# A change to a kernel

A Trainium2 kernel in raw Bass. Each change is traced through the code before it is run; then its result is given, and at the end why.

## The inputs

The reference program's inputs, by name, type and shape:

~~~text
x: float32 [32, 112, 512]
ctx_2048: float32 [32, 375, 512]
mask_BxS2_ik0: int32 [32, 375]
L0_attn_qkv: float32 [512, 1536]
L0_attn_o_proj: float32 [512, 512]
L0_attn_gamma: float32 [512]
L0_attn_beta: float32 [512]
L0_xattn_Wq: float32 [512, 512]
L0_xattn_bq: float32 [512]
L0_xattn_Wk: float32 [512, 512]
L0_xattn_bk: float32 [512]
L0_xattn_Wv: float32 [512, 512]
L0_xattn_bv: float32 [512]
L0_xattn_Wo: float32 [512, 512]
L0_xattn_bo: float32 [512]
L0_xattn_ln_gamma: float32 [512]
L0_xattn_ln_beta: float32 [512]
L0_xattn_residual_scale: float32 []
L0_ffn_w1: float32 [2048, 512]
L0_ffn_b1: float32 [2048]
L0_ffn_w2: float32 [512, 2048]
L0_ffn_b2: float32 [512]
~~~

## The kernel

This version passes the check below. Parts that the changes do not touch are left out, as marked.

~~~python
from contextlib import ExitStack
import concourse.bass as bass
from concourse import mybir
F32 = mybir.dt.float32
F32R = mybir.dt.float32r
BF16 = mybir.dt.bfloat16
I32 = mybir.dt.int32
ALU = mybir.AluOpType
ACT = mybir.ActivationFunctionType
AX_X = mybir.AxisListType.X
AX_XY = mybir.AxisListType.XY
B, S, D = 32, 112, 512
T = 375
TP = 376
P = 128
C = D // P
GB = 4
NG = B // GB
GT = GB * S
# ... lines 20 to 23 left out
HID = 2048
M = HID // P
EPS = 1e-5
QMAX = 127.0
QEPS = 1e-8
ROUND = 12582912.0
E50 = 5.184705528587072e21
EM50 = 1.9287498479639178e-22
XSCALE = float(HD) ** -0.5
ASCALE = float(D) ** -0.5
RES = 4
UT = 2
PASSES = ((0, 0), (0, 1), (1, 0))
LEFT = {}
def wait(eng, sem, value):
    if isinstance(value, int) and value <= 0:
        return
    eng.wait_ge(sem, value)
# ... lines 42 to 51 left out
class Names:
    def __init__(self, nc, ctx, tag):
        self.nc, self.ctx, self.tag = nc, ctx, tag
    def sb(self, name, shape, dt=F32):
        return self.ctx.enter_context(self.nc.sbuf_tensor(f"{self.tag}_{name}", shape, dt))
    def banks(self, name, n, dt=F32, width=512):
        return [self.ctx.enter_context(self.nc.psum_tensor(f"{self.tag}_{name}{i}", [P, width], dt)) for i in range(n)]
    def sem(self, name):
        if self.tag == "sa":
            LEFT.setdefault("counts", []).append(self.nc.alloc_semaphore(name=f"{self.tag}_{name}"))
            return LEFT["counts"][-1]
        return self.ctx.enter_context(self.nc.semaphore(f"{self.tag}_{name}"))
def row(ap, n=S):
    return ap.rearrange("(a d) -> a d", a=1).broadcast_to([n, ap.shape[0]])
def self_attention(nc, x, wqT, wkT, wvT, wo, gamma, beta, xwq, xbq, w1, w2, xw, ctxT, tokens, wraw, wA, wZ, wQ, w1q, w2q, sw1, sw2, x1_d, q_d):
# ... lines 67 to 71 left out
    LEFT.update(w1q=w1q, w2q=w2q, stays=stays, cx=[t[:, :, 0:TP] for t in xn], wo=(qraw, xw[2]), x1_out=x1_out, q_out=q_out, qb=qb)
    with ExitStack() as ctx:
# ... lines 74 to 94 left out
        st, mv, ve, rstd = (n.sb("st", [S, GB, 6]), n.sb("mv", [S, GB, 2]), n.sb("ve", [S, GB]), n.sb("rstd", [S, GB]))
# ... lines 96 to 104 left out
        stat, ve_ok, rstd_ok, xhat_ok = n.sem("stat"), n.sem("ve_ok"), n.sem("rstd_ok"), n.sem("xhat_ok")
# ... lines 106 to 122 left out
        LAST = NG - 1
# ... lines 124 to 129 left out
        def pieces(g):
            lo = g * GT % D
# ... lines 132 to 140 left out
        def _(sp):
# ... lines 142 to 153 left out
            def rows(g):
                sp.dma_start(own[g % 2][:, 0:tiles(g), :], x_t[:, tile0(g):tile0(g) + tiles(g), :]).then_inc(r_in[g % 2], 16)
# ... lines 156 to 255 left out
        def _(act):
# ... lines 257 to 260 left out
            def queries(g, chunks=range(C)):
                for c in chunks:
# ... lines 263 to 265 left out
                    bank = query_bank(g, c)
# ... lines 267 to 279 left out
            def turned(g):
                for c in range(C):
# ... lines 282 to 285 left out
                    nc.scalar.activation(xnT[:, c, :], bX[c][:, 0:GT], ACT.Identity,
                                         bias=bet[:, c:c + 1], scale=gam[:, c:c + 1]).then_inc(xnT_ok, 1)
            def mixed(g):
                for c in range(C):
                    act.wait_ge(ut_done, 4 * g + c + 1)
                    nc.scalar.activation(gT[:, c, :], bX[c][:, 0:GT], ACT.Identity,
                                         bias=bet[:, c:c + 1], scale=gam[:, c:c + 1]).then_inc(u32_ok, 1)
                    for at, size, to in pieces(g):
                        high = nc.scalar.activation(u[0][:, c, to:to + size], bX[c][:, at:at + size], ACT.Identity,
                                                    bias=bet[:, c:c + 1], scale=gam[:, c:c + 1])
# ... lines 296 to 339 left out
        def _(dve):
# ... lines 341 to 345 left out
            def statistics(g):
                if g == 0:
                    dve.wait_ge(x0_in, 16)
                else:
                    dve.wait_ge(x_in[g % 2], 16 * ((g + 1) // 2))
                for j in range(GB):
                    nc.vector.bn_stats(st[:, j, :], xh[g % 2][:, j, :]).then_inc(stat, 1)
                dve.wait_ge(stat, 8 * g + 4)
                dve.sem_inc(agg_go)
                for j in range(GB):
                    nc.vector.bn_aggr(mv[:, j, :], st[:, j, :]).then_inc(stat, 1)
                dve.wait_ge(stat, 8 * g + 8)
                nc.vector.tensor_scalar(ve[:], mv[:, :, 1], EPS, None, ALU.add).then_inc(ve_ok, 1)
# ... lines 359 to 399 left out
            def unit(g):
                par, pair = g % 2, g // 2
                nch = C if par == 0 else 1
                scale = sw1[:, pair * C:pair * C + C] if par == 0 else sw2[:, pair:pair + 1]
                tile = unit_rows(g)
                line = tile[:].rearrange("p c d -> p (c d)")
                rows = tile[:] if par == 0 else line
# ... lines 407 to 430 left out
            def split(g):
                wait(dve, g_done, 4 * g)
                for c in range(C):
# ... lines 434 to 436 left out
                    nc.vector.tensor_tensor(xn[1][:, c, :], xnT[:, c, :], xn[0][:, c, :].bitcast(F32),
                                            ALU.subtract).then_inc(xlo_ok, 1)
            def body(g):
# ... lines 440 to 449 left out
                if g == LAST:
                    dve.wait_ge(g_done, 4 * NG)
# ... lines 452 to 456 left out
                nc.vector.tensor_tensor(sc[:].rearrange("p b s -> p (b s)"), bS[0:S, 0:GT],
                                        causal[:].rearrange("p b s -> p (b s)"), ALU.add).then_inc(sc_ok, 1)
# ... lines 459 to 461 left out
                nc.vector.tensor_scalar(nbias[:], nmax[:], -ASCALE, None, ALU.mult).then_inc(nb_ok, 1)
# ... lines 463 to 467 left out
                for j in range(GB):
                    nc.vector.tensor_scalar(pr[:, j, :], pr[:, j, :], rinv[:, j:j + 1], None, ALU.mult).then_inc(pn_ok, 1)
# ... lines 470 to 515 left out
        def _(pe):
# ... lines 517 to 595 left out
            def body(g):
# ... lines 597 to 613 left out
                for part in (range(C - 1), range(C - 1, C)):
                    pe.wait_ge(g_ok, 4 * g + part[-1] + 1)
# ... lines 616 to 642 left out
            idle = xnT[:, 0, 0:D // 2].bitcast(BF16)
# ... lines 644 to 665 left out
def cross_attention(nc, ctxT, maskT, craw, w, bk, bv, bo, ln_gamma, ln_beta, rscale, x1_d, q_d, x2_d, x2_first, amax):
    later = ExitStack()
    x2_out = [later.enter_context(nc.semaphore(f"left_x2_out{p}")) for p in range(2)]
    LEFT.update(later=later, x2_out=x2_out)
    with ExitStack() as ctx:
        n = Names(nc, ctx, "xa")
        NT = B * S // P
# ... lines 673 to 678 left out
        identb, w1q, w2q = n.sb("identb", [P, P], BF16), LEFT["w1q"], LEFT["w2q"]
# ... lines 680 to 688 left out
        CR = 2
# ... lines 690 to 692 left out
        st, mv, ve, rstd, rr = n.sb("st", [P, 6]), n.sb("mv", [P, 2]), n.sb("ve", [P, 1]), n.sb("rstd", [P, 1]), n.sb("rr", [P, 1])
        ve2, rstd2, ve3, rstd3 = (n.sb(k, [P, 1]) for k in ("ve2", "rstd2", "ve3", "rstd3"))
        rows, top = n.sb("rows", [P, NT]), n.sb("top", [P, 1])
# ... lines 696 to 704 left out
        o_done, dl_ok, st_ok, mv_ok, ve_ok, rstd_ok, rr_ok = n.sem("o_done"), n.sem("dl_ok"), n.sem("st_ok"), n.sem("mv_ok"), n.sem("ve_ok"), n.sem("rstd_ok"), n.sem("rr_ok")
        x1b_ok, y_ok, y2_ok, st2_ok, mv2_ok, ve2_ok, rstd2_ok = n.sem("x1b_ok"), n.sem("y_ok"), n.sem("y2_ok"), n.sem("st2_ok"), n.sem("mv2_ok"), n.sem("ve2_ok"), n.sem("rstd2_ok")
# ... lines 707 to 722 left out
        def pieces(b):
            lo = b * S % (CR * P)
# ... lines 725 to 741 left out
        def _(sp):
# ... lines 743 to 755 left out
            sp.wait_ge(x1_out, 16 * NG)
            sp.dma_start(wraw_o[:], xwo).then_inc(wo_in, 16)
            sp.wait_ge(q_out, 16 * (NG + 1))
# ... lines 759 to 776 left out
        def _(pool):
            nc.gpsimd.memset(half[:], -0.5).then_inc(const_ok, 1)
            nc.gpsimd.memset(ones[:], 1.0).then_inc(const_ok, 1)
            pool.wait_ge(q_out, 16 * (NG + 1))
# ... lines 781 to 786 left out
            def x1_beta(t):
# ... lines 788 to 790 left out
                nc.gpsimd.tensor_tensor(x1[t % 2][:], x1[t % 2][:], bet[:], ALU.add).then_inc(x1b_ok, 1)
            def norm(t):
                pool.wait_ge(ve_ok, t + 1)
                nc.gpsimd.tensor_tensor(rstd[:], ve[:], half[:], ALU.pow).then_inc(rstd_ok, 1)
# ... lines 795 to 797 left out
            def body(b, par, pair):
                tail = tile_of(b - 1)
                for h in range(C):
                    if not (last(b) and h >= 2):
                        pool.wait_ge(pr_ok, 12 * b + 3 * h + 3)
                        wait(pool, ps_ok, 4 * b + h)
                        nc.gpsimd.tensor_tensor(psum01[:], third(h, 0), third(h, 1), ALU.add).then_inc(p01_ok, 1)
# ... lines 805 to 807 left out
                        nc.gpsimd.tensor_tensor(psum[:, :, value_columns(h)], psum01[:], third(h, 2), ALU.add).then_inc(ps_ok, 1)
# ... lines 809 to 820 left out
        def _(act):
# ... lines 822 to 827 left out
            def keys(b, m):
                act.wait_ge(k_done, 4 * b + m + 1)
                nc.scalar.activation(kf[:, m, :], bKV[0][:, 0:TP], ACT.Identity, bias=bkt[:, m:m + 1]).then_inc(k_ok, 1)
# ... lines 831 to 835 left out
            def attended_high(h):
                lo = (B - 1) * S % (CR * P)
                act.wait_ge(at_ok, 2 * (B - 1) + 1)
                act.wait_ge(o_done, NT - CR)
                nc.scalar.activation(cT[0][:, h, lo:lo + S], at[:, value_columns(h)], ACT.Identity, bias=bvt[:, h:h + 1]).then_inc(cthi_ok, 1)
# ... lines 841 to 845 left out
            def probabilities(b, block):
                act.wait_ge(sc_done, 3 * b + block + 1)
                for h, t, size, slot in score_pieces[block]:
# ... lines 849 to 851 left out
                    nc.scalar.activation(pr[h][:, :, t * S:(t + size) * S], bSC[0:TW, :, slot * S:(slot + size) * S], ACT.Exp,
                                         scale=XSCALE).then_inc(exp_ok, 1)
# ... lines 854 to 873 left out
            for i, ints, bank in w2_blocks:
                act.wait_ge(w2_turn, i + 1)
                nc.scalar.copy(ints, bank.rearrange("p (m o) -> p m o", m=M2)).then_inc(w2_ok, 1)
        @block.vector
        def _(dve):
            def split_low(b, par):
                dve.wait_ge(chi_ok, b)
                nc.vector.tensor_tensor(cx[par][1], craw, cx[par][0].bitcast(F32), ALU.subtract).then_inc(clo_ok, 1)
# ... lines 882 to 884 left out
            nc.vector.tensor_scalar(keep[:], keep[:], 0.5, E50, ALU.is_gt, ALU.mult).then_inc(top_ok, 1)
# ... lines 886 to 889 left out
            nc.vector.tensor_tensor(rs2[:], rs[:], rs[:], ALU.mult).then_inc(top_ok, 1)
            dve.wait_ge(top_ok, 5)
            def output_weights(c):
# ... lines 893 to 895 left out
                nc.vector.tensor_tensor(w["o"][1][:, c, :], wraw_o[:, c, :], w["o"][0][:, c, :].bitcast(F32), ALU.subtract).then_inc(wo_ok, 1)
            def high_part(b, h, at=at):
                for lo, size, to in pieces(b):
                    hi = nc.vector.tensor_scalar(cT[0][:, h, to:to + size], at[:, h % 2 * S + lo:h % 2 * S + lo + size], bvt[:, h:h + 1], None, ALU.add)
                hi.then_inc(cthi_ok, 1)
            def low_part(b, h, at=at):
                dve.wait_ge(cthi_ok, 4 * b + h + 1)
                for lo, size, to in pieces(b):
                    low = nc.vector.scalar_tensor_tensor(out=cT[1][:, h, to:to + size], in0=at[:, h % 2 * S + lo:h % 2 * S + lo + size],
                                                         scalar=bvt[:, h:h + 1], in1=cT[0][:, h, to:to + size].bitcast(F32),
                                                         op0=ALU.add, op1=ALU.subtract)
                low.then_inc(ctlo_ok, 1)
            def attended(b, p):
                q, bank = 2 * b + p, bPV[p]
                if first(b) and p == 0:
                    dve.wait_ge(q_out, 16 * (NG + 1))
                dve.wait_ge(sum_done, q + 1)
                nc.vector.reciprocal(rinv, bank[:, 2 * S:4 * S]).then_inc(ri_ok, 1)
                dve.wait_ge(ri_ok, q + 1)
                nc.vector.tensor_tensor(at, bank[:, 0:2 * S], rinv, ALU.mult).then_inc(at_ok, 1)
# ... lines 916 to 922 left out
            def attended_last():
# ... lines 924 to 927 left out
                def rest(h):
                    own = rinv[:, value_columns(h)]
                    dve.wait_ge(ri_ok, q + h)
                    nc.vector.tensor_tensor(own, pair_bank(B - 1, h)[:, value_columns(h)], own, ALU.mult).then_inc(at_ok, 1)
# ... lines 932 to 937 left out
                nc.vector.tensor_tensor(at, bPV[0][:, 0:2 * S], rinv, ALU.mult).then_inc(at_ok, 1)
# ... lines 939 to 945 left out
            def biased_norm1(t, st, mv):
                o = bKV[1][:, 0:D]
                dve.wait_ge(o_done, t + 1)
                nc.vector.bn_stats(st[:], o).then_inc(st_ok, 1)
                dve.wait_ge(st_ok, t + 1)
                dve.sem_inc(agg_go)
                nc.vector.bn_aggr(mv[:], st[:]).then_inc(mv_ok, 1)
                dve.wait_ge(mv_ok, t + 1)
                nc.vector.tensor_scalar(ve[:], mv[:, 1:2], rs2[:, 0:1], EPS, ALU.mult, ALU.add).then_inc(ve_ok, 1)
                dve.wait_ge(y2_ok, t)
                nc.vector.scalar_tensor_tensor(out=dl, in0=o, scalar=mv[:, 0:1], in1=gam[:], op0=ALU.subtract,
                                               op1=ALU.mult).then_inc(y_ok, 1)
            def result_sum(t):
                dve.wait_ge(rstd_ok, t + 1)
                nc.vector.tensor_tensor(rr[:], rstd[:], rs[:], ALU.mult).then_inc(rr_ok, 1)
                dve.wait_ge(rr_ok, t + 1)
                dve.wait_ge(y_ok, t + 1)
                dve.wait_ge(x1b_ok, t + 1)
                nc.vector.scalar_tensor_tensor(out=x1[t % 2][:], in0=dl, scalar=rr[:, 0:1], in1=x1[t % 2][:], op0=ALU.mult,
                                               op1=ALU.add).then_inc(y2_ok, 1)
            def result_moments(t, mv, ve2):
                dve.wait_ge(y2_ok, t + 1)
                nc.vector.bn_stats(st[:], x1[t % 2][:]).then_inc(st2_ok, 1)
                dve.wait_ge(st2_ok, t + 1)
                dve.sem_inc(agg_go)
                nc.vector.bn_aggr(mv[:], st[:]).then_inc(mv2_ok, 1)
                dve.wait_ge(mv2_ok, t + 1)
                nc.vector.tensor_scalar(ve2[:], mv[:, 1:2], EPS, None, ALU.add).then_inc(ve2_ok, 1)
            def result_norm(t, mv, rstd2):
                dve.wait_ge(rstd2_ok, t + 1)
                nc.vector.tensor_scalar(x1[t % 2][:], x1[t % 2][:], mv[:, 0:1], rstd2[:, 0:1], ALU.subtract, ALU.mult).then_inc(x2_ok, 1)
            def result_max(t):
                dve.wait_ge(x2_ok, t + 1)
                nc.vector.tensor_reduce(rows[:, t:t + 1], x1[t % 2][:], AX_X, ALU.max,
                                        apply_absolute_value=True).then_inc(amax_ok, 1)
            def tail1(t, mv=mv, st=st):
                if t == 0:
                    dve.wait_ge(small_in, 16 * NSMALL)
                    dve.wait_ge(q_out, 16 * (NG + 1))
                dve.wait_ge(o_done, t + 1)
                nc.vector.tensor_tensor(dl, bKV[1][:, 0:D], bot[:], ALU.add).then_inc(dl_ok, 1)
                dve.wait_ge(dl_ok, t + 1)
                nc.vector.bn_stats(st[:], dl).then_inc(st_ok, 1)
                dve.wait_ge(st_ok, t + 1)
                dve.sem_inc(agg_go)
                nc.vector.bn_aggr(mv[:], st[:]).then_inc(mv_ok, 1)
                dve.wait_ge(mv_ok, t + 1)
                nc.vector.tensor_scalar(ve[:], mv[:, 1:2], rs2[:, 0:1], EPS, ALU.mult, ALU.add).then_inc(ve_ok, 1)
                nc.vector.scalar_tensor_tensor(out=dl, in0=dl, scalar=mv[:, 0:1], in1=gam[:], op0=ALU.subtract,
                                               op1=ALU.mult).then_inc(y_ok, 1)
            def tail2(t):
                dve.wait_ge(rstd_ok, t + 1)
                nc.vector.tensor_tensor(rr[:], rstd[:], rs[:], ALU.mult).then_inc(rr_ok, 1)
                dve.wait_ge(rr_ok, t + 1)
                dve.wait_ge(y_ok, t + 1)
                dve.wait_ge(x1b_ok, t + 1)
                nc.vector.scalar_tensor_tensor(out=x1[t % 2][:], in0=dl, scalar=rr[:, 0:1], in1=x1[t % 2][:], op0=ALU.mult,
                                               op1=ALU.add).then_inc(y2_ok, 1)
                dve.wait_ge(y2_ok, t + 1)
                nc.vector.bn_stats(st[:], x1[t % 2][:]).then_inc(st2_ok, 1)
                dve.wait_ge(st2_ok, t + 1)
                dve.sem_inc(agg_go)
                nc.vector.bn_aggr(mv[:], st[:]).then_inc(mv2_ok, 1)
                dve.wait_ge(mv2_ok, t + 1)
                nc.vector.tensor_scalar(ve2[:], mv[:, 1:2], EPS, None, ALU.add).then_inc(ve2_ok, 1)
            def tail3(t):
                dve.wait_ge(rstd2_ok, t + 1)
                nc.vector.tensor_scalar(x1[t % 2][:], x1[t % 2][:], mv[:, 0:1], rstd2[:, 0:1], ALU.subtract, ALU.mult).then_inc(x2_ok, 1)
                dve.wait_ge(x2_ok, t + 1)
                nc.vector.tensor_reduce(rows[:, t:t + 1], x1[t % 2][:], AX_X, ALU.max,
# ... lines 1016 to 1019 left out
            def limits(b, block):
                for i, (h, t0, size, slot) in enumerate(score_pieces[block]):
# ... lines 1022 to 1024 left out
            def body(b, par, pair):
# ... lines 1026 to 1035 left out
                if last(b):
                    biased_norm1(tail, st, mv)
# ... lines 1038 to 1055 left out
            result_moments(NT - 1, mv, ve3)
# ... lines 1057 to 1059 left out
            nc.vector.tensor_reduce(top[:], rows[:, 0:NT - 1], AX_X, ALU.max).then_inc(top_ok, 1)
            dve.wait_ge(top_ok, 6)
            row_maxima(0, top)
            result_norm(NT - 1, mv, rstd3)
            result_max(NT - 1)
            dve.wait_ge(amax_ok, NT)
            row_maxima(2, rows[:, NT - 1:NT])
        @block.tensor
        def _(pe):
            def keys(b, par, m):
                wait(pe, k_ok, 4 * b + m)
                for c in range(C):
                    for k, (l, r) in enumerate(PASSES):
# ... lines 1073 to 1075 left out
            def values(b, par, t):
# ... lines 1077 to 1080 left out
                for c in range(C):
                    for k, (l, r) in enumerate(PASSES):
# ... lines 1083 to 1085 left out
            def output(b):
                t = tile_of(b)
                own = slice(t % CR * P, t % CR * P + P)
# ... lines 1089 to 1092 left out
                biased = t >= NT - 2
                if last(b):
                    pe.wait_ge(y_ok, t)
# ... lines 1096 to 1098 left out
                if biased:
                    pe.wait_ge(one_ok, 1)
                    nc.tensor.matmul(bKV[1][:, 0:D], one, bot[0:1, :], start=True, stop=False)
                for c in range(C):
                    if last(b):
                        pe.wait_ge(ctlo_ok, 4 * b + c + 1)
                    for k, (l, r) in enumerate(PASSES):
                        mm = nc.tensor.matmul(bKV[1][:, 0:D], cT[l][:, c, own], w["o"][r][:, c, :],
                                              start=c == 0 and k == 0 and not biased, stop=c == C - 1 and k == 2)
# ... lines 1108 to 1113 left out
            def attend(b, par, h):
                s, bank = 4 * b + h, pair_bank(b, h)
# ... lines 1116 to 1122 left out
                for t in range(TC):
                    for j in range(NJ):
                        mm = nc.tensor.matmul(bank[j * HD:(j + 1) * HD, value_columns(h)], v[par][:, t, h * P + j * HD:h * P + (j + 1) * HD],
# ... lines 1126 to 1138 left out
            def scores(b, par, block):
# ... lines 1140 to 1143 left out
                for i in range(TC + 1):
                    h, t = divmod((TC + 1) * block + i, TC)
                    for j in range(NJ):
                        own = slice(j * HD, (j + 1) * HD)
# ... lines 1148 to 1182 left out
            for i, ints, bank in w2_blocks:
                wait(pe, w2_ok, i - NJ + 1)
                for m in range(M2):
                    mm = nc.tensor.transpose(bank[:, m * P:(m + 1) * P], ints[:, m, :], identb[:])
# ... lines 1187 to 1190 left out
def ffn(nc, w1q, w2q, sw1, sw2, b1, b2, x2_d, x2_first, amax, h_d, out):
    with ExitStack() as ctx:
        n = Names(nc, ctx, "ff")
        HALF = RES * GT
        hr = n.sb("hr", [P, M, HALF])
        Q4, M2 = M // 4, M // 2
        hs = n.sb("hs", [P, 2, Q4 * GT])
        TU = UT * P
        NU = B * S // TU
# ... lines 1200 to 1210 stand in the diff
        hq = n.sb("hq", [P, 2, M, TU], BF16)
        W = Q4 * GT
        hqf = hq[:].rearrange("p u m t -> p (u m t)")
        ring = [hqf[:, 0:2 * W].bitcast(F32), hqf[:, 2 * W:4 * W].bitcast(F32), hs[:, 0, :], hs[:, 1, :]]
        b1t, b2t, s2 = n.sb("b1", [P, M]), n.sb("b2", [P, D]), n.sb("s2", [P, D])
        diag = s2[:].rearrange("p (c q) -> p c q", c=C)
        s1x = n.sb("s1x", [P, M])
        xm = n.sb("xm", [P, 4])
        spread = n.sb("spread", [P, P])
        hm, hx = n.sb("hm", [P, NG * 4 + 2]), n.sb("hx", [P, 4])
        warm = n.sb("warm", [P, 1])
# ... lines 1222 to 1228 stand in the diff
        small_in, b2_in, x_in = n.sem("small_in"), n.sem("b2_in"), [n.sem(f"x_in{p}") for p in range(2)]
        zero_ok, const_ok = n.sem("zero_ok"), n.sem("const_ok")
        xm_ok, xsp_ok, xt_all, xs_ok = n.sem("xm_ok"), n.sem("xsp_ok"), n.sem("xt_all"), n.sem("xs_ok")
        diag_ok, row_done, row_ok = n.sem("diag_ok"), n.sem("row_done"), n.sem("row_ok")
        xra_ok, xr_ok, xq_ok, xt_done, xqT_ok = n.sem("xra_ok"), n.sem("xr_ok"), n.sem("xq_ok"), n.sem("xt_done"), n.sem("xqT_ok")
# ... lines 1234 to 1243 stand in the diff
        block = ctx.enter_context(nc.Block())
        x_v = x2_d.rearrange("(g b) s d -> g s b d", b=GB)
        xr_v = x2_d.rearrange("b s d -> (b s) d").rearrange("(u j p) d -> u p j d", j=UT, p=P)
        out_v = out.rearrange("b s d -> (b s) d").rearrange("(u j p) d -> u p j d", j=UT, p=P)
        h_v = h_d.rearrange("g k p w -> (g k p w)").rearrange("(p m t) -> p m t", p=P, m=M)
        def last(g):
            return isinstance(g, int) and g == NG - 1
        def round_tokens(eng, on, g, par):
            wait(eng, x_in[par], 8 * (g - par) + (16 if par else 0))
            for j in range(GB):
                on.tensor_scalar(xt[par][:, j, :], xt[par][:, j, :], xm[0:S, 3:4], ROUND, ALU.mult, ALU.add).then_inc(xr_ok, 1)
            wait(eng, xt_done, 4 * g)
            for j in range(GB):
                eng.wait_ge(xr_ok, 4 * g + j)
                on.tensor_scalar(xq[:, j, :], xt[par][:, j, :], -ROUND, None, ALU.add).then_inc(xq_ok, 1)
        def hidden_part(u, lo, hi):
            i = u % NUH
            return hr[:, lo:hi, i * TU:(i + 1) * TU]
        def narrowed(eng, u):
            eng.wait_ge(hq_ok[0], u + len(PIECES))
            wait(eng, hq_ok[1], u)
        def groups(eng, body, start, stop):
            for g in range(start, min(start + 2, stop)):
                body(g, g % 2)
            if stop - start > 4:
                with eng.Fori(start // 2 + 1, stop // 2) as g:
                    body(g * 2, 0)
                    body(g * 2 + 1, 1)
            else:
                for g in range(start + 2, stop):
                    body(g, g % 2)
        @block.sync
        def _(sp):
            def load_x(g, par):
                wait(sp, xq_ok, 4 * (g - 1))
                if g == 2:
                    sp.wait_ge(xqa_ok, len(OTHER))
                if g == NG - 1:
# ... lines 1282 to 1284 left out
            def spill(g, par):
                for k in range(4):
                    sp.wait_ge(h_ok, M * g + Q4 * (k + 1))
                    sp.dma_start(h_v[:, Q4 * k:Q4 * (k + 1), (g - RES) * GT:(g - RES + 1) * GT],
                                 ring[k].rearrange("p (m t) -> p m t", m=Q4)).then_inc(h_out[k], 16)
                    if k == 0 and g + 2 < NG:
                        load_x(g + 2, par)
            load_x(1, 1)
            sp.dma_start(b1t[:], b1).then_inc(small_in, 16)
# ... lines 1294 to 1303 stand in the diff
            def hidden_back(i):
                u, k = divmod(i, 4)
                if k == 0:
                    narrowed(sp, u)
                own = (slice(None), slice(Q4 * k, Q4 * (k + 1)), slice(u * TU, (u + 1) * TU))
# ... lines 1309 to 1316 stand in the diff
                    hidden_back(sent)
# ... lines 1318 to 1328 stand in the diff
                nc.gpsimd.memset(t[:], 0.0).then_inc(zero_ok, 1)
                pool.wait_ge(zero_ok, i + 1)
                nc.gpsimd.affine_select(out=t[:], in_=t[:], compare_op=ALU.not_equal, fill=1.0, base=0,
                                        pattern=[[-1, P]], channel_multiplier=1).then_inc(const_ok, 1)
                if i == 0:
                    nc.gpsimd.memset(magic[:], ROUND).then_inc(const_ok, 1)
                    nc.gpsimd.memset(minus[:], -ROUND).then_inc(const_ok, 1)
            nc.gpsimd.memset(ones[:], 1.0).then_inc(const_ok, 1)
            nc.gpsimd.memset(half[:], -0.5).then_inc(const_ok, 1)
            pool.wait_ge(const_ok, 6)
            pool.wait_ge(xs_ok, 3)
            pool.wait_ge(xq_ok, 4)
# ... lines 1341 to 1349 stand in the diff
                nc.gpsimd.tensor_scalar(nmean[:], mv[:, :, 0], -1.0, None, ALU.mult).then_inc(pow_ok, 1)
                nc.gpsimd.tensor_tensor(rstd[:, u % 3, :], ve[:], half[:, 0:UT], ALU.pow).then_inc(pow_ok, 1)
                pool.wait_ge(pow_ok, 2 * u + 2)
                nc.gpsimd.tensor_tensor(shift[:, u % 3, :], nmean[:], rstd[:, u % 3, :], ALU.mult).then_inc(rstd_ok, 1)
            def norm_last(u, j):
                pool.wait_ge(ve_ok, u + j + 1)
                if j == 0:
# ... lines 1357 to 1366 stand in the diff
                        norm_last(u, j)
        @block.scalar
        def _(act):
            act.wait_ge(const_ok, 3)
            nc.scalar.activation(warm[:], magic[:], ACT.Gelu)
            act.wait_ge(xs_ok, 2)
            for i, (j, cols) in enumerate(OTHER):
                nc.scalar.activation(xt[0][:, j, cols], xt[0][:, j, cols], ACT.Identity, bias=magic[0:S, 0:1], scale=xm[0:S, 3:4]).then_inc(xra_ok, 1)
                act.wait_ge(xra_ok, i + 1)
                nc.scalar.activation(xq[:, j, cols], xt[0][:, j, cols], ACT.Identity, bias=minus[0:S, 0:1]).then_inc(xqa_ok, 1)
# ... lines 1377 to 1383 left out
            def hidden(g, par, where):
                for k in range(4):
                    for m in range(Q4):
                        i = k * Q4 + m
                        act.wait_ge(h_done, M * g + i + 1)
                        if m == 0 and where is None:
                            wait(act, h_out[k], 16 * (g - RES))
                            wait(act, hm_ok, 4 * (g - 1) + k + 1 if g > RES else 0)
                        dst = hr[:, i, span(g * GT, GT)] if where else ring[k][:, m * GT:(m + 1) * GT]
                        nc.scalar.activation(dst, bF[i % 4][:, 0:GT], ACT.Gelu, bias=b1t[:, i:i + 1],
                                             scale=s1x[:, i:i + 1]).then_inc(h_ok, 1)
            groups(act, lambda g, par: hidden(g, par, True), 0, RES)
            groups(act, lambda g, par: hidden(g, par, None), RES, NG)
            def normalised(u):
                act.wait_ge(rstd_ok, u + 1)
                for j in range(UT):
                    nc.scalar.activation(acc[u % 3][:, j, :], acc[u % 3][:, j, :], ACT.Identity, bias=shift[:, u % 3, j:j + 1],
                                         scale=rstd[:, u % 3, j:j + 1]).then_inc(o_ok, 1)
# ... lines 1402 to 1410 stand in the diff
                if u >= NUH:
                    act.wait_ge(h_in[u - NUH], 16 * 4)
# ... lines 1413 to 1421 stand in the diff
            normalised(NU - 2)
        @block.vector
        def _(dve):
            nc.vector.tensor_reduce(xm[0:S, 0:1], amax[:], AX_X, ALU.max).then_inc(xm_ok, 1)
            dve.wait_ge(xm_ok, 1)
            nc.vector.tensor_copy(spread[0:S, :], xm[0:S, 0:1].broadcast_to([S, P])).then_inc(xsp_ok, 1)
            dve.wait_ge(xt_all, 1)
            nc.vector.tensor_reduce(xm[:, 1:2], bF[0][:, 0:S], AX_X, ALU.max).then_inc(xm_ok, 1)
            dve.wait_ge(xm_ok, 2)
            nc.vector.tensor_scalar(xm[:, 2:3], xm[:, 1:2], 1.0 / QMAX, QEPS, ALU.mult, ALU.max).then_inc(xs_ok, 1)
# ... lines 1432 to 1434 left out
            def absmax(g, par, where):
                for k in range(4):
                    if where:
                        dve.wait_ge(h_ok, M * g + Q4 * (k + 1))
                        nc.vector.tensor_reduce(hm[:, span(4 * g + k, 1)], hr[:, Q4 * k:Q4 * (k + 1), span(g * GT, GT)],
                                                AX_XY, ALU.max, apply_absolute_value=True).then_inc(hm_ok, 1)
                    src = ring[k]
                    ends = () if where else (2, 3, 4) if last(g) and k == 3 else (Q4,)
                    for i, (lo, hi) in enumerate(zip((0,) + ends, ends)):
                        dve.wait_ge(h_ok, M * g + Q4 * k + hi)
                        nc.vector.tensor_reduce(hm[:, span(4 * g + k + i, 1)], src[:, lo * GT:hi * GT], AX_X,
                                                ALU.max, apply_absolute_value=True).then_inc(hm_ok, 1)
                    if k == 1 and not last(g):
                        tokens(g + 1, 1 - par)
            def tokens(g, par):
                wait(dve, h_done, M * (g - 1))
# ... lines 1451 to 1453 left out
            for j, cols in FIRST:
                nc.vector.tensor_scalar(xt[0][:, j, cols], xt[0][:, j, cols], xm[0:S, 3:4], ROUND, ALU.mult, ALU.add).then_inc(xr_ok, 1)
            for i, (j, cols) in enumerate(FIRST):
                dve.wait_ge(xr_ok, i + 1)
                nc.vector.tensor_scalar(xq[:, j, cols], xt[0][:, j, cols], -ROUND, None, ALU.add).then_inc(xq_ok, 2 if i == 2 else 1)
            nc.vector.tensor_scalar(s1x[:], sw1[:], xm[:, 2:3], None, ALU.mult).then_inc(xs_ok, 1)
# ... lines 1460 to 1463 left out
            for c in range(C):
                nc.vector.tensor_scalar(diag[:, c, :], identf[:], sw2[:, c:c + 1], None, ALU.mult).then_inc(diag_ok, 1)
            groups(dve, lambda g, par: absmax(g, par, True), 0, RES)
            groups(dve, lambda g, par: absmax(g, par, None), RES, NG)
            dve.wait_ge(hm_ok, 4 * NG + 2)
            nc.vector.tensor_reduce(hx[:, 0:1], hm[:], AX_X, ALU.max).then_inc(xm_ok, 1)
            dve.wait_ge(xm_ok, 3)
            nc.vector.tensor_copy(spread[:], hx[:, 0:1].broadcast_to([P, P])).then_inc(hsp_ok, 1)
            dve.wait_ge(ht_all, 1)
            nc.vector.tensor_reduce(hx[:, 1:2], bF[1][:, 0:P], AX_X, ALU.max).then_inc(hall_ok, 1)
            dve.wait_ge(hall_ok, 1)
            nc.vector.tensor_scalar(hx[:, 2:3], hx[:, 1:2], 1.0 / QMAX, QEPS, ALU.mult, ALU.max).then_inc(hsc_ok, 1)
            dve.wait_ge(hsc_ok, 1)
# ... lines 1477 to 1492 stand in the diff
                wait(dve, y2_ok, i - 1)
                nc.vector.tensor_tensor(y[j], bF[i % 8][:, 0:D], s2[:], ALU.mult).then_inc(y_ok, 1)
# ... lines 1495 to 1503 stand in the diff
                for j in range(lo, hi):
                    nc.vector.bn_aggr(mv[:, j, :], st[:, j, :]).then_inc(mv_ok, 1)
                dve.wait_ge(mv_ok, UT * u + hi)
                nc.vector.tensor_scalar(ve[:, lo:hi], mv[:, lo:hi, 1], EPS, None, ALU.add).then_inc(ve_ok, 1)
            narrow(0)
            dve.wait_ge(row_ok, 1)
            nc.vector.tensor_scalar(s2[:], s2[:], hx[:, 2:3], None, ALU.mult).then_inc(hsc_ok, 1)
            narrow(1)
            dve.wait_ge(hsc_ok, 3)
            for u in range(NU - 1):
                residual(u, 0)
                residual(u, 1)
# ... lines 1516 to 1528 stand in the diff
                for _ in range(count):
                    nc.tensor.matmul(bF[3][:, 0:D], w1q[:, 0, 0:P], w1q[:, 0, 0:D], start=True, stop=True)
            idle(2)
            pe.wait_ge(const_ok, 1)
            def turn_block(c, j):
                return nc.tensor.transpose(turn[c][:, j * S:(j + 1) * S], xq[:, j, c * P:(c + 1) * P], ident[0:S, 0:S])
            def turned(g):
                pe.wait_ge(xq_ok, 4 * g + 4)
# ... lines 1537 to 1541 left out
            def turned_first():
                for j, sem, count in ((0, xq_ok, 1), (1, xq_ok, 2), (3, xqa_ok, 1), (2, xq_ok, 4)):
# ... lines 1544 to 1550 left out
            def layer1(g, par):
# ... lines 1552 to 1554 left out
                for m in range(M):
                    wait(pe, h_ok, M * g + m - 3)
                    for c in range(C):
                        if early and m == 0:
                            pe.wait_ge(xqT_ok if c < 2 else xqTa_ok, (1, 4, 1, 2)[c])
                        mm = nc.tensor.matmul(bF[m % 4][:, 0:GT], w1q[:, c, m * P:(m + 1) * P], xqT[par][:, c, :], start=c == 0, stop=c == C - 1)
# ... lines 1561 to 1564 left out
            nc.tensor.transpose(bF[0][:, 0:S], spread[0:S, :], identf[0:S, 0:S]).then_inc(xt_all, 1)
            idle(8)
            pe.wait_ge(const_ok, 6)
            turned_first()
            groups(pe, layer1, 0, NG - 2)
            layer1(NG - 2, 0)
            layer1(NG - 1, 1)
            pe.wait_ge(h_ok, M * NG - 3)
            pe.wait_ge(diag_ok, C)
            for c in range(C):
# ... lines 1575 to 1582 stand in the diff
                                          start=m == 0, stop=m == M - 1)
                if hi == M:
                    mm.then_inc(q_used, 1)
            pe.wait_ge(row_ok, 1)
            pe.wait_ge(hall_ok, 1)
            for i, (lo, hi) in enumerate(PIECES):
                pe.wait_ge(hq_ok[0], i + 1)
                for j in range(UT):
                    part(0, j, lo, hi)
            for u in range(1, NU):
# ... lines 1593 to 1599 stand in the diff
    x2_d = nc.dram_tensor("x2_scratch", [B, S, D], F32, kind="Internal").ap()
    h_d = nc.dram_tensor("h_scratch", [NG - RES, 4, P, M // 4 * GT], F32, kind="Internal").ap()
    weight = lambda ctx, name: [ctx.enter_context(nc.sbuf_tensor(f"{name}{i}", [P, C, D], F32R)) for i in range(2)]
    with ExitStack() as whole:
        w1q, w2q, sw1, sw2, amax = (whole.enter_context(nc.sbuf_tensor(name, shape, dt)) for name, shape, dt in (
            ("w1q", [P, C, HID], BF16), ("w2q", [P, M, D], BF16), ("sw1", [P, M], F32), ("sw2", [P, C], F32),
            ("amax", [S, B], F32)))
        tokens = whole.enter_context(nc.sbuf_tensor("tokens", [S, GB, D], F32))
        with ExitStack() as attention:
            wA, wZ, wQ = weight(attention, "wA"), weight(attention, "wZ"), weight(attention, "wQ")
            wraw = attention.enter_context(nc.sbuf_tensor("wraw", [P, C, D], F32))
            self_attention(nc, a["x"], a["wqT"], a["wkT"], a["wvT"], a["wo"], a["gamma"], a["beta"], a["xwq"], a["xbq"],
                           a["w1"], a["w2"], (a["xwk"], a["xwv"], a["xwo"]), a["ctxT"], tokens, wraw, wA, wZ, wQ, w1q, w2q, sw1, sw2, x1_d, q_d)
            cross_attention(nc, a["ctxT"], a["maskT"], wraw[:, :, 0:TP], {"k": wA, "v": wZ, "o": wQ}, a["xbk"], a["xbv"], a["xbo"],
                            a["ln_gamma"], a["ln_beta"], a["rscale"], x1_d, q_d, x2_d, tokens, amax)
        ffn(nc, w1q, w2q, sw1, sw2, a["b1"], a["b2"], x2_d, tokens, amax, h_d, out)
# ... lines 1616 to 1651 left out
~~~

## The check

Each version is built for the chip and then run in the instruction-level simulator with its race detector on. The run must end, and the outputs must be finite and agree with the reference within bounds. A version can fail by a data race, a semaphore race, a deadlock, NaN or inf, wrong values, a read of memory that it has not written, or a refusal by the build. The simulator fills memory that was never written with NaN and refuses most reads of bytes that still belong to an earlier tile.

## Change 1, to the kernel above

~~~diff
--- before.py
+++ after.py
@@ -1200,11 +1200,14 @@
         NUH = HALF // TU
         acc = [w1q[:, p, :].bitcast(F32).rearrange("p (j d) -> p j d", j=UT) for p in range(3)]
         MA = 10
-        PIECES = ((0, 1), (1, 2), (2, 4), (4, 8), (8, 12), (12, 16))
+        PIECES = ((0, 1), (1, 2), (2, 4), (8, 12), (4, 8), (12, 16))
+        OWN = (0, 3)
+        NACT = len(PIECES) - len(OWN)
         ident, identf, ones = n.sb("ident", [P, P], BF16), n.sb("identf", [P, P]), n.sb("ones", [P, P])
         xt1 = n.sb("xt1", [P, GB, D])
         xt = [x2_first, xt1[0:S]]
-        xr = [xt1[:, UT * p:UT * p + UT, :] for p in range(2)]
+        XR = 4
+        xr = [xt1[:, UT * p:UT * p + UT, :] for p in range(2)] + [hs[:, p, 0:UT * D].rearrange("p (j d) -> p j d", j=UT) for p in range(2)]
         xqs = n.sb("xqs", [P, GB * D], BF16)
         xq = xqs[0:S].rearrange("s (b d) -> s b d", b=GB)
         xqT = [n.sb(f"xqT{p}", [P, C, GT], BF16) for p in range(2)]
@@ -1222,7 +1225,7 @@
         magic, minus, half = n.sb("magic", [P, 1]), n.sb("minus", [P, 1]), n.sb("half", [P, GB])
         both = xqs[:].bitcast(F32)
         y = [both[:, 0:D], both[:, D:2 * D]]
-        st, mv, ve, rstd = n.sb("st", [P, UT, 6]), n.sb("mv", [P, UT, 2]), n.sb("ve", [P, UT]), n.sb("rstd", [P, 3, UT])
+        st, mv, ve, rstd = n.sb("st", [P, UT + 1, 6]), n.sb("mv", [P, UT, 2]), n.sb("ve", [P, UT]), n.sb("rstd", [P, 3, UT])
         nmean, shift = n.sb("nmean", [P, UT]), n.sb("shift", [P, 3, UT])
         bF = n.banks("bF", 8)
         turn = [bF[4 + k][:].bitcast(BF16) for k in range(C)]
@@ -1234,10 +1237,13 @@
         xqa_ok, xqTa_ok = n.sem("xqa_ok"), n.sem("xqTa_ok")
         FIRST = ((0, slice(0, D)), (1, slice(0, D)), (2, slice(0, D // 2)))
         OTHER = ((3, slice(0, D)), (2, slice(D // 2, D)))
+        SIDES = (slice(0, D // 2), slice(D // 2, D))
+        LAST = ((0, slice(0, D)), (1, SIDES[0]), (1, SIDES[1]))
         h_done, h_ok, hm_ok, h_out = n.sem("h_done"), n.sem("h_ok"), n.sem("hm_ok"), [n.sem(f"h_out{k}") for k in range(4)]
         hsp_ok, ht_all, hall_ok, hsc_ok = n.sem("hsp_ok"), n.sem("ht_all"), n.sem("hall_ok"), n.sem("hsc_ok")
         h_in, hrnd_ok, hq_ok = [n.sem(f"h_in{i}") for i in range(NUH)], n.sem("hrnd_ok"), [n.sem(f"hq_ok{i}") for i in range(2)]
-        q_used, x2_in = n.sem("q_used"), [n.sem(f"x2_in{p}") for p in range(2)]
+        hown_ok = n.sem("hown_ok")
+        q_used, x2_in = n.sem("q_used"), [n.sem(f"x2_in{p}") for p in range(XR)]
         y_ok, y2_ok, st_ok, mv_ok, ve_ok, rstd_ok, o_ok, o_out = (n.sem("y_ok"), n.sem("y2_ok"), n.sem("st_ok"), n.sem("mv_ok"),
                                                                    n.sem("ve_ok"), n.sem("rstd_ok"), n.sem("o_ok"), [n.sem(f"o_out{p}") for p in range(3)])
         x2b_ok, pow_ok, o_last = n.sem("x2b_ok"), n.sem("pow_ok"), n.sem("o_last")
@@ -1294,10 +1300,16 @@
             sp.dma_start(b2t[:], row(b2, P)).then_inc(b2_in, 16)
             for g in range(2, RES + 2):
                 load_x(g, g % 2)
-            groups(sp, spill, RES, NG)
+            def rows(u):
+                sp.dma_start(xr[u % XR], xr_v[u]).then_inc(x2_in[u % XR], 16)
+            groups(sp, spill, RES, NG - 1)
+            sp.wait_ge(xq_ok, 4 * NG)
+            rows(0)
+            rows(1)
+            spill(NG - 1, (NG - 1) % 2)
             for k in range(4):
                 sp.wait_ge(h_out[k], 16 * (NG - RES))
-            sp.wait_ge(xq_ok, 4 * NG)
+            sp.wait_ge(hm_ok, 4 * NG + 2)
             def results(u):
                 sp.wait_ge(o_ok, UT * u + UT)
                 sp.dma_start(out_v[u], acc[u % 3]).then_inc(o_out[u % 3], 16)
@@ -1309,8 +1321,9 @@
                 sp.dma_start(hr[own], h_v[own]).then_inc(h_in[u], 16)
             sent = 0
             for u in range(NU):
-                wait(sp, y2_ok, UT * (u - 1))
-                sp.dma_start(xr[u % 2], xr_v[u]).then_inc(x2_in[u % 2], 16)
+                if u + 2 < NU:
+                    wait(sp, y2_ok, UT * (u - 1))
+                    rows(u + 2)
                 if u >= 3:
                     results(u - 3)
                 while sent < min(4 * NUH, (5 * u + 6) // 2):
@@ -1318,11 +1331,11 @@
                     sent += 1
             results(NU - 3)
             results(NU - 2)
-            for j in range(UT):
-                sp.wait_ge(o_last, j + 1)
-                sp.dma_start(out_v[NU - 1][:, j], acc[(NU - 1) % 3][:, j]).then_inc(o_out[(NU - 1) % 3], 16)
+            for i, (j, cols) in enumerate(LAST):
+                sp.wait_ge(o_last, i + 1)
+                sp.dma_start(out_v[NU - 1][:, j, cols], acc[(NU - 1) % 3][:, j, cols]).then_inc(o_out[(NU - 1) % 3], 16)
             for p in range(3):
-                sp.wait_ge(o_out[p], 16 * len(range(p, NU, 3)) + (16 * (UT - 1) if p == (NU - 1) % 3 else 0))
+                sp.wait_ge(o_out[p], 16 * len(range(p, NU, 3)) + (16 * (len(LAST) - 1) if p == (NU - 1) % 3 else 0))
         @block.gpsimd
         def _(pool):
             for i, t in enumerate((identf, ident)):
@@ -1341,9 +1354,9 @@
             for g in range(1, NG):
                 round_tokens(pool, nc.gpsimd, g, g % 2)
             def biased(u):
-                pool.wait_ge(x2_in[u % 2], 16 * (u // 2) + 16)
+                pool.wait_ge(x2_in[u % XR], 16 * (u // XR) + 16)
                 for j in range(UT):
-                    nc.gpsimd.tensor_tensor(xr[u % 2][:, j, :], xr[u % 2][:, j, :], b2t[:], ALU.add).then_inc(x2b_ok, 1)
+                    nc.gpsimd.tensor_tensor(xr[u % XR][:, j, :], xr[u % XR][:, j, :], b2t[:], ALU.add).then_inc(x2b_ok, 1)
             def norm(u):
                 pool.wait_ge(ve_ok, u + 1)
                 wait(pool, o_ok, UT * (u - 2))
@@ -1357,10 +1370,12 @@
                     pool.wait_ge(o_ok, UT * (u - 2))
                 nc.gpsimd.tensor_tensor(rstd[:, u % 3, j:j + 1], ve[:, j:j + 1], half[:, 0:1], ALU.pow).then_inc(rstd_ok, 1)
             pool.wait_ge(b2_in, 16)
-            biased(0)
+            for u in range(3):
+                biased(u)
             for u in range(NU):
+                if u + 3 < NU:
+                    biased(u + 3)
                 if u < NU - 1:
-                    biased(u + 1)
                     norm(u)
                 else:
                     for j in range(UT):
@@ -1402,9 +1417,10 @@
             act.wait_ge(row_done, 1)
             nc.scalar.copy(s2[:], bF[0][:, 0:D]).then_inc(row_ok, 1)
             act.wait_ge(hsc_ok, 2)
-            for lo, hi in PIECES:
-                h = hidden_part(0, lo, hi)
-                nc.scalar.activation(h, h, ACT.Identity, bias=magic[:, 0:1], scale=hx[:, 3:4]).then_inc(hrnd_ok, 1)
+            for i, (lo, hi) in enumerate(PIECES):
+                if i not in OWN:
+                    h = hidden_part(0, lo, hi)
+                    nc.scalar.activation(h, h, ACT.Identity, bias=magic[:, 0:1], scale=hx[:, 3:4]).then_inc(hrnd_ok, 1)
             for k in range(2):
                 act.wait_ge(h_out[k], 16 * (NG - RES))
             for u in range(1, NU):
@@ -1413,9 +1429,10 @@
                 for lo, hi in ((0, MA), (MA, M)):
                     h = hidden_part(u, lo, hi)
                     nc.scalar.activation(h, h, ACT.Identity, bias=magic[:, 0:1], scale=hx[:, 3:4]).then_inc(hrnd_ok, 1)
-                act.wait_ge(hrnd_ok, len(PIECES) + 2 * u)
-                wait(act, q_used, 2 * (u - 2) + 2)
-                nc.scalar.activation(hq[:, u % 2, MA:M, :], hidden_part(u, MA, M), ACT.Identity, bias=minus[:, 0:1]).then_inc(hq_ok[1], 1)
+                if u > 1:
+                    act.wait_ge(hrnd_ok, NACT + 2 * u)
+                    wait(act, q_used, 2 * (u - 2) + 2)
+                    nc.scalar.activation(hq[:, u % 2, MA:M, :], hidden_part(u, MA, M), ACT.Identity, bias=minus[:, 0:1]).then_inc(hq_ok[1], 1)
                 if u >= 3:
                     normalised(u - 3)
             normalised(NU - 3)
@@ -1477,16 +1494,29 @@
             nc.vector.reciprocal(hx[:, 3:4], hx[:, 2:3]).then_inc(hsc_ok, 1)
             for k in range(2):
                 dve.wait_ge(h_out[k], 16 * (NG - RES))
+            def magic_own(i):
+                h = hidden_part(0, *PIECES[OWN[i]])
+                nc.vector.tensor_scalar(h, h, hx[:, 3:4], ROUND, ALU.mult, ALU.add).then_inc(hown_ok, 1)
             def narrow(u):
                 if u == 0:
+                    dve.wait_ge(hsc_ok, 2)
+                    magic_own(0)
                     for i, (lo, hi) in enumerate(PIECES):
-                        dve.wait_ge(hrnd_ok, i + 1)
+                        if i in OWN:
+                            dve.wait_ge(hown_ok, OWN.index(i) + 1)
+                        else:
+                            dve.wait_ge(hrnd_ok, i if i < OWN[1] else i - 1)
                         nc.vector.tensor_scalar(hq[:, 0, lo:hi, :], hidden_part(0, lo, hi), -ROUND, None,
                                                 ALU.add).then_inc(hq_ok[0], 1)
+                        if i == 1:
+                            magic_own(1)
                     return
-                dve.wait_ge(hrnd_ok, len(PIECES) + 2 * u - 1)
+                dve.wait_ge(hrnd_ok, NACT + 2 * u - 1)
                 wait(dve, q_used, 2 * (u - 2) + 2)
                 nc.vector.tensor_scalar(hq[:, u % 2, 0:MA, :], hidden_part(u, 0, MA), -ROUND, None, ALU.add).then_inc(hq_ok[0], 1)
+                if u == 1:
+                    dve.wait_ge(hrnd_ok, NACT + 2 * u)
+                    nc.vector.tensor_scalar(hq[:, u % 2, MA:M, :], hidden_part(u, MA, M), -ROUND, None, ALU.add).then_inc(hq_ok[1], 1)
             def residual(u, j):
                 i = UT * u + j
                 dve.wait_ge(q_used, i + 1)
@@ -1495,9 +1525,27 @@
                 dve.wait_ge(x2b_ok, i + 1)
                 dve.wait_ge(y_ok, i + 1)
                 wait(dve, o_out[u % 3], 16 * (u // 3))
-                nc.vector.tensor_tensor(acc[u % 3][:, j, :], y[j], xr[u % 2][:, j, :], ALU.add).then_inc(y2_ok, 1)
+                nc.vector.tensor_tensor(acc[u % 3][:, j, :], y[j], xr[u % XR][:, j, :], ALU.add).then_inc(y2_ok, 1)
                 dve.wait_ge(y2_ok, i + 1)
                 nc.vector.bn_stats(st[:, j, :], acc[u % 3][:, j, :]).then_inc(st_ok, 1)
+            def last_side(k):
+                u, cols, bank = NU - 1, SIDES[k], bF[(UT * NU - 1 + k) % 8]
+                i = UT * u + 1
+                dve.wait_ge(q_used, i + 1 + k)
+                wait(dve, y2_ok, i - 1)
+                nc.vector.tensor_tensor(y[1][:, cols], bank[:, 0:D // 2], s2[:, cols], ALU.mult).then_inc(y_ok, 1)
+                dve.wait_ge(x2b_ok, i + 1)
+                dve.wait_ge(y_ok, i + 1 + k)
+                dve.wait_ge(o_out[u % 3], 16 * (u // 3))
+                nc.vector.tensor_tensor(acc[u % 3][:, 1, cols], y[1][:, cols], xr[u % XR][:, 1, cols], ALU.add).then_inc(y2_ok, 1)
+                dve.wait_ge(y2_ok, i + 1 + k)
+                nc.vector.bn_stats(st[:, 1 + k, :], acc[u % 3][:, 1, cols]).then_inc(st_ok, 1)
+            def statistics_last():
+                dve.wait_ge(st_ok, UT * NU + 1)
+                dve.wait_ge(rstd_ok, NU - 1)
+                nc.vector.bn_aggr(mv[:, 1, :], st[:, 1:3, :].rearrange("p k s -> p (k s)")).then_inc(mv_ok, 1)
+                dve.wait_ge(mv_ok, UT * NU)
+                nc.vector.tensor_scalar(ve[:, 1:2], mv[:, 1:2, 1], EPS, None, ALU.add).then_inc(ve_ok, 1)
             def statistics(u, lo, hi):
                 dve.wait_ge(st_ok, UT * u + hi)
                 wait(dve, rstd_ok, u)
@@ -1516,13 +1564,15 @@
                 statistics(u, 0, UT)
                 if u + 2 < NU:
                     narrow(u + 2)
-            for j in range(UT):
-                residual(NU - 1, j)
-                statistics(NU - 1, j, j + 1)
-            for j in range(UT):
+            residual(NU - 1, 0)
+            statistics(NU - 1, 0, 1)
+            last_side(0)
+            last_side(1)
+            statistics_last()
+            for j, cols in LAST:
                 dve.wait_ge(rstd_ok, NU + j)
-                nc.vector.tensor_scalar(acc[(NU - 1) % 3][:, j, :], acc[(NU - 1) % 3][:, j, :], mv[:, j, 0:1], rstd[:, (NU - 1) % 3, j:j + 1],
-                                        ALU.subtract, ALU.mult).then_inc(o_last, 1)
+                nc.vector.tensor_scalar(acc[(NU - 1) % 3][:, j, cols], acc[(NU - 1) % 3][:, j, cols], mv[:, j, 0:1],
+                                        rstd[:, (NU - 1) % 3, j:j + 1], ALU.subtract, ALU.mult).then_inc(o_last, 1)
         @block.tensor
         def _(pe):
             def idle(count):
@@ -1575,8 +1625,10 @@
                 mm = nc.tensor.matmul(bF[0][:, c * P:(c + 1) * P], ones[:], diag[:, c, :], start=True, stop=True)
             mm.then_inc(row_done, 1)
             pe.wait_ge(h_ok, M * NG)
+            idle(6)
             pe.wait_ge(hsp_ok, 1)
             nc.tensor.transpose(bF[1][:, 0:P], spread[:], identf[:]).then_inc(ht_all, 1)
+            idle(6)
             def part(u, j, lo, hi):
                 for m in range(lo, hi):
                     mm = nc.tensor.matmul(bF[(UT * u + j) % 8][:, 0:D], hq[:, u % 2, m, j * P:(j + 1) * P], w2q[:, m, :],
@@ -1593,7 +1645,15 @@
                 wait(pe, y_ok, UT * (u - 4) + UT)
                 narrowed(pe, u)
                 for j in range(UT):
-                    part(u, j, 0, M)
+                    if u == NU - 1 and j == 1:
+                        pe.wait_ge(y_ok, UT * NU - 7)
+                        for k in range(2):
+                            for m in range(M):
+                                mm = nc.tensor.matmul(bF[(UT * NU - 1 + k) % 8][:, 0:D // 2], hq[:, u % 2, m, P:2 * P], w2q[:, m, SIDES[k]],
+                                                      start=m == 0, stop=m == M - 1)
+                            mm.then_inc(q_used, 1)
+                    else:
+                        part(u, j, 0, M)
 def build(nc, a, out):
     x1_d = nc.dram_tensor("x1_scratch", [B, S, D], F32, kind="Internal").ap()
     q_d = nc.dram_tensor("q_scratch", [2, B, P, C, S], F32, kind="Internal").ap()
~~~

### Trace

1. Hunks in order.
 - PIECES reordered, with OWN=(0,3) and NACT=4; `xr` grows to four slots, two of them in `hs`.
 - `st` gains a third row.
 - SIDES, LAST and `hown_ok` are added, and `x2_in` grows to four.
 - SP: `rows`, a split spill loop, a wait on `hm_ok`, loads two units ahead, three final stores.
 - Pool: `biased` runs three units ahead.
 - ACT: rounds only pieces outside OWN; its low-end `hq` write is skipped for u=1.
 - DVE: `magic_own`, a second `hq` write at u=1, `last_side`, `statistics_last`, the LAST loop.
 - PE: `idle(6)` twice, and a split last output.

 Constants: NG=8, GT=448, M=16, TU=256, NU=14, NUH=7, MA=10.

2. Early `rows(0)`, `rows(1)`. They write `xt1`, also `xt[1]`. Could a token group still be read there? `sp.wait_ge(xq_ok, 4 * NG)` needs 32: DVE's FIRST gives 1+1+2=4, and Pool's `round_tokens` gives 4 for each of g=1..7. Pool starts these only after `pool.wait_ge(xq_ok, 4)`, so 32 means the last read is over. Could SP block for ever here? `load_x(7)` is issued inside spill(5), and groups over 4..6 run 4, 5, 6. Layer 7's ring waits of 16*3 need spills 4 to 6 only. No cycle appears.

3. `xr[2]`, `xr[3]` lie in `hs`, which is `ring[2]` and `ring[3]`; 1024 of 1792 columns are used. Readers are the spills and `absmax`. SP waits `h_out[k]` at 64, which is four spills, then `hm_ok` at 34. `absmax` gives 4 per group plus 2 more in the last (ends 2, 3, 4), so 34 is the total, all from DVE. The slots are free.

4. Reuse of `xr`. At SP trip u, `rows(u+2)` overwrites the slot of unit u-2 after `y2_ok` at 2(u-1). For u=2 that is 2, both residuals of unit 0. For u=11, rows(13) waits 20, which covers unit 9. `biased` waits `16*(u//4)+16` on its own slot semaphore: unit 13 in slot 1 needs 64, and units 1, 5, 9, 13 supply it.

 Does Pool's look-ahead deadlock? At Pool trip u, biased(u+3) needs SP trip u+1, which needs `y2_ok` 2u, that is residual(u-1). This needs biased(u-1), issued long before, and norm work only from earlier trips. For u=0, biased(3) needs SP trip 1, whose predecessors wait only on narrow(0). It progresses.

5. First unit's pieces. ACT rounds indices 1, 2, 4, 5, so `hrnd_ok` reaches 4. DVE waits `i if i < OWN[1] else i - 1`: 1, 2, 3, 4. Right. `magic_own` rounds m=0 and m=8..11 into `hr`, under `hown_ok` 1 and 2; the scale `hx[:, 3:4]` is guarded by `hsc_ok` 2. PE consumes (8,12) before (4,8), but `start=m == 0` still comes first and m=15 last, so the accumulation holds.

6. Unit 1 of `hq`. DVE now does `hq[:, u % 2, 0:MA, :]` with `hq_ok[0]`, then, after `hrnd_ok` at 6, `hq[:, u % 2, MA:M, :]` with `.then_inc(hq_ok[1], 1)`. ACT keeps the same `hq_ok[1]` for u=2 and later. Two engines therefore increment `hq_ok[1]`. Is ACT's first increment ordered after DVE's?

 ACT at u=2 waits `hrnd_ok` at 4+4=8, all from ACT itself, and `q_used` at 2*(2-2)+2=2. PE raises `q_used` to 2 at the end of unit 0, whose waits are `hq_ok[0]` up to 6 (narrow(0)), `row_ok` and `hall_ok`. None of these needs narrow(1). DVE issues narrow(1) after narrow(0) and the `s2` multiply, with no increment that ACT awaits before its u=2 write. `act.wait_ge(hsc_ok, 2)` is earlier still.

7. Consequence on the waiters. `narrowed(pe, 1)` waits `hq_ok[0]` at 7 and `hq_ok[1]` at 1. A legal schedule:
 - DVE finishes its first half of unit 1, so `hq_ok[0]`=7, and is slow on its second.
 - PE finishes unit 0, so `q_used`=2.
 - ACT writes unit 2 into `hq[:, 0, MA:M, :]` and raises `hq_ok[1]` to 1.
 - PE passes and reads `hq[:, 1, MA:M, :]` that DVE has not written.

 SP's `narrowed(sp, 1)` can likewise pass while DVE still reads `hr` of unit 1. Before the change ACT alone raised `hq_ok[1]`, and ACT's queue is strict FIFO as the Trainium skill states, so value 1 could mean only unit 1.

8. Does usual timing hide it? By the Trainium skill's ScalarE rate of 0.833 ns per element, ACT's unit 2 rounding alone covers 16*256=4096 elements, about 3.4 µs, after unit 1's rounding has ended. DVE's 6*256=1536 elements probably finish first. Values would then likely be right, but the order is by duration only. A detector that follows waits sees two unordered increments able to meet the wait at 1. From u=3 on, ACT waits `q_used` at 4, which follows PE's unit 1, so the exposure is u=2 alone.

9. Last unit. `last_side` has i=27: `q_used` 28 and 29, banks 27%8=3 and 28%8=4. Bank 4 was last read for index 20, and PE waits `y_ok` at 21; bank 3 held index 19, covered by the wait at 20. `y[1]` was last read for index 25, covered by `y2_ok` 26. `o_out[1]` at 64 covers units 1, 4, 7, 10. The counts agree.

10. Last statistics. `st_ok` at 29 covers both half-row `bn_stats`; `st` rows 1 and 2 give 12 values per partition. `mv_ok` is 26+1+1=28. `ve_ok` reaches 14 and 15, which `norm_last` awaits. Column 1 of `ve` is rewritten after `rstd_ok` 13. The LAST loop waits `rstd_ok` 14, 15, 15; `o_last` reaches 3. The final `o_out[1]` count is 16*5+32=112, from 4+3 stores. All close.

11. `idle(6)` writes `bF[3]`. ACT's reads of that bank ended by `h_ok` at 128, and the next use is by PE in order. It reads `w1q[:, 0, ...]`, which aliases `acc[0]`; DVE writes that only after `q_used` 1, issued later by PE, whose matmuls complete in program order. Closed.

12. Weighing. The fault is the shared `hq_ok[1]`: ACT's increment for unit 2 and DVE's for unit 1 are unordered, and waits at 1 on PE and SP can be met by either. The resulting data race on `hq[:, 1, MA:M, :]` follows from it and needs an unlikely schedule, while the ambiguous wait is present on every schedule. The forecast is a semaphore race; a pass is possible only if the detector judges the observed timing.

Verdict before the run: it fails with a semaphore race (chance of passing: 17 in 100).

### Result

The version failed with a semaphore race.

~~~text
SemaphoreRace: Activation (I-16325) increments semaphore 142:ff_hq_ok1 from 1 to 2 and is not ordered after SP (I-15682)'s wait for it >= 1, which can be met by DVE (I-16620) (incremented it to 1) and also by this update: on hardware the wait may pass after either.
~~~

## Trying a fix

Steps 6 and 7 found this: Activation I-16325 is ACT's unit 2 increment of `hq_ok[1]`, 1 to 2; SP I-15682 is `narrowed(sp, 1)`'s wait at 1; DVE I-16620 made the unit 1 increment. ACT must await count 1 before its unit 2 write.

~~~diff
--- before.py
+++ after.py
@@ -1431,4 +1431,6 @@
                     nc.scalar.activation(h, h, ACT.Identity, bias=magic[:, 0:1], scale=hx[:, 3:4]).then_inc(hrnd_ok, 1)
                 if u > 1:
+                    if u == 2:
+                        act.wait_ge(hq_ok[1], 1)
                     act.wait_ge(hrnd_ok, NACT + 2 * u)
                     wait(act, q_used, 2 * (u - 2) + 2)
~~~

ACT's first increment now follows DVE's, so the waits at 1 on SP and PE can be met by DVE's alone; later increments follow in ACT's order. The new wait closes no cycle: DVE's second half of unit 1 needs `row_ok`, `hsc_ok` work and `hrnd_ok` 6, all supplied by ACT before unit 2. No count or space changes. The remaining risk is a second fault in the change that the first one hid. Chance of passing: 88 in 100.

The patched version passed the check.

The run confirms that `act.wait_ge(hq_ok[1], 1)` orders ACT's first increment after DVE's and closes no cycle; the patched version was not run on a chip. It cures the fault and gives up only ACT's freedom to write unit 2 ahead of DVE's second unit 1 write. "ACT must await count 1" is too strong: a separate count would also do. "all supplied by ACT" is false: DVE raises `hsc_ok`.

## Why change 1 failed

The deciding rule comes from the message and from how the race detector treats a wait for at least a count: an increment that the wait did not count is safe when it is ordered after the wait, or after the increments that the wait counted. ACT's unit 2 increment was ordered after neither. Before the change ACT raised every count itself, in queue order.

A chip could be harmed: the Trainium skill's overview says engines synchronize only through semaphores. Were DVE late, PE could read unwritten `hq` (not run).

The trace in hindsight. The trace's forecast was right. Steps 6 and 7 decided it. Step 1 is false: "its low-end `hq` write is skipped" should be the upper end, `MA:M`, m=10 to 15. Step 8's "probably finish first" held in the run: the message shows DVE's increment first. That `q_used` 4 follows PE's unit 1 is true, but "so the exposure is u=2 alone" rests on a PE wait that is itself ambiguous in the failing version. The other counts (`hm_ok` 34, `st_ok` 29, `o_out[1]` 112) recompute. The patched version's pass bears out steps 2 to 5 and 9 to 11 for the simulator only, and tests none of those hunks alone.

To carry over. When a change moves one trip's work to another engine but keeps its completion semaphore, check, for each wait on it, that every increment the wait does not count is ordered after that wait or after the increments it counts. Where one is ordered after neither, add a wait that gives one of these orders, or give each engine its own count and recount the waiters.
